# A change to a kernel

A Trainium2 kernel in raw Bass. Each change is traced through the code before it is run; then its result is given, and at the end why.

## The reference

~~~python
import numpy as np
import jax
import jax.numpy as jnp
def _softmax(x, axis=-1):
    return jax.nn.softmax(x, axis=axis)
def _gelu(x):
    return jax.nn.gelu(x, approximate=True)
def _silu(x):
    return jax.nn.silu(x)
def _sigmoid(x):
    return jax.nn.sigmoid(x)
def _layernorm(x, axis=-1, eps=1e-05):
    m = jnp.mean(x, axis=axis, keepdims=True)
    v = jnp.var(x, axis=axis, keepdims=True)
    return (x - m) / jnp.sqrt(v + eps)
def _scatter_add(tgt, idx, src, axis=0):
    return tgt.at[idx].add(src)
def _segment_sum(src, seg, n):
    return jax.ops.segment_sum(src, seg, n)
kernel_name = 'mk_xattn_ffn_d1_seqx_r4_490dae'
def setup_inputs(seed: int=0):
    np.random.seed(seed)
    _w = jnp.asarray
    def _rec_inputs():
        import jax
        import jax.numpy as jnp
        _rk = jax.random.key(seed)
        x = 7.22e-05 + 1 * jax.random.normal(jax.random.fold_in(_rk, 1), (2, 1024, 256), jnp.float32)
        _lenS = 1024 - jax.random.randint(jax.random.fold_in(_rk, 7), (2,), 0, max(1, 1024 // 4) + 1, jnp.int32)
        _lenS2 = 77 - jax.random.randint(jax.random.fold_in(_rk, 8), (2,), 0, max(1, 77 // 4) + 1, jnp.int32)
        _ctx_1024P = jax.random.normal(jax.random.fold_in(_rk, 11), (2, 16, 256), jnp.float32)
        _ctx_1024c = jax.random.dirichlet(jax.random.fold_in(_rk, 511), 0.3 * jnp.ones((16,), jnp.float32), (2, 77))
        _ctx_1024t = jnp.einsum('bsk,bkd->bsd', _ctx_1024c, _ctx_1024P)
        _ctx_1024t = _ctx_1024t * jax.lax.rsqrt(jnp.mean(jnp.square(_ctx_1024t)) + 1e-12) * 0.953939
        ctx_1024 = 0.000227908 + 0.99994 * (_ctx_1024t + 0.3 * jax.random.normal(jax.random.fold_in(_rk, 611), (2, 77, 256), jnp.float32))
        return (x, ctx_1024)
    x, ctx_1024 = _rec_inputs()
    def _L0_xattn_setup():
        import jax, jax.numpy as jnp
        import numpy as np
        EMBED_DIM = 256
        N_HEAD = 16
        HEAD_DIM = EMBED_DIM // N_HEAD
        key = jax.random.key(seed)
        k1, k2, k3, k4, k5, k6 = jax.random.split(key, 6)
        B, T, MEM = (4, 512, 64)
        x = jax.random.normal(k1, (B, T, EMBED_DIM), dtype=jnp.float32)
        ext_mem = jax.random.normal(k2, (B, MEM, EMBED_DIM), dtype=jnp.float32)
        W_attn = jax.random.normal(k3, (EMBED_DIM, 3 * EMBED_DIM), dtype=jnp.float32) / np.sqrt(EMBED_DIM)
        b_attn = jax.random.normal(k4, (3 * EMBED_DIM,), dtype=jnp.float32) * 0.02
        W_proj = jax.random.normal(k5, (EMBED_DIM, EMBED_DIM), dtype=jnp.float32) / np.sqrt(EMBED_DIM)
        b_proj = jax.random.normal(k6, (EMBED_DIM,), dtype=jnp.float32) * 0.02
        return {'x': x, 'ext_mem': ext_mem, 'W_attn': W_attn, 'b_attn': b_attn, 'W_proj': W_proj, 'b_proj': b_proj}
    _L0_xattn_all = _L0_xattn_setup()
    _L0_xattn_in = {k: v for k, v in _L0_xattn_all.items() if k in ('W_attn', 'b_attn', 'W_proj', 'b_proj')}
    del _L0_xattn_all
    def _L0_ffn_setup():
        import jax, jax.numpy as jnp
        import numpy as np
        EPS = 1e-06
        LN_EPS = 1e-05
        def _absmean_core(W):
            gamma = jnp.mean(jnp.abs(W)) + EPS
            Ws = W / gamma
            Wq = jnp.sign(Ws) * jnp.minimum(jnp.round(jnp.abs(Ws)), 1.0)
            return (Wq, gamma)
        @jax.custom_vjp
        def absmean(W):
            return _absmean_core(W)[0]
        def _absmean_fwd(W):
            Wq, gamma = _absmean_core(W)
            return (Wq, gamma)
        def _absmean_bwd(gamma, g):
            return (g / gamma,)
        absmean.defvjp(_absmean_fwd, _absmean_bwd)
        def layernorm(x, w, b, eps=LN_EPS):
            mu = jnp.mean(x, axis=-1, keepdims=True)
            var = jnp.mean((x - mu) ** 2, axis=-1, keepdims=True)
            return (x - mu) * jax.lax.rsqrt(var + eps) * w + b
        key = jax.random.key(seed)
        k1, k2, k3 = jax.random.split(key, 3)
        d, h = (256, 1024)
        B, T = (8, 512)
        return {'x': jax.random.normal(k1, (B, T, d), jnp.float32), 'W_fc': jax.random.normal(k2, (h, d), jnp.float32), 'ln_w': jnp.ones((h,), jnp.float32), 'ln_b': jnp.zeros((h,), jnp.float32), 'W_proj': jax.random.normal(k3, (d, h), jnp.float32)}
    _L0_ffn_all = _L0_ffn_setup()
    _L0_ffn_in = {k: v for k, v in _L0_ffn_all.items() if k in ('W_fc', 'ln_w', 'ln_b', 'W_proj')}
    del _L0_ffn_all
    return {'x': x, 'ctx_1024': ctx_1024, 'L0_xattn_W_attn': _L0_xattn_in['W_attn'], 'L0_xattn_b_attn': _L0_xattn_in['b_attn'], 'L0_xattn_W_proj': _L0_xattn_in['W_proj'], 'L0_xattn_b_proj': _L0_xattn_in['b_proj'], 'L0_ffn_W_fc': _L0_ffn_in['W_fc'], 'L0_ffn_ln_w': _L0_ffn_in['ln_w'], 'L0_ffn_ln_b': _L0_ffn_in['ln_b'], 'L0_ffn_W_proj': _L0_ffn_in['W_proj']}
def reference(x, ctx_1024, L0_xattn_W_attn, L0_xattn_b_attn, L0_xattn_W_proj, L0_xattn_b_proj, L0_ffn_W_fc, L0_ffn_ln_w, L0_ffn_ln_b, L0_ffn_W_proj):
    import jax
    import jax.numpy as jnp
    def _L0_xattn_ref(x, ext_mem, W_attn, b_attn, W_proj, b_proj):
        import jax, jax.numpy as jnp
        import numpy as np
        EMBED_DIM = 256
        N_HEAD = 16
        HEAD_DIM = EMBED_DIM // N_HEAD
        B, T, C = x.shape
        qkv = x @ W_attn + b_attn
        q, k, v = jnp.split(qkv, 3, axis=2)
        to_heads = lambda t: t.reshape(B, -1, N_HEAD, HEAD_DIM).transpose(0, 2, 1, 3)
        q, k, v = (to_heads(q), to_heads(k), to_heads(v))
        mem_k = to_heads(ext_mem)
        k = jnp.concatenate([mem_k, k], axis=2)
        v = jnp.concatenate([mem_k, v], axis=2)
        mem_len = k.shape[2] - T
        att = jnp.einsum('bhtd,bhsd->bhts', q, k) * (1.0 / np.sqrt(HEAD_DIM))
        causal = jnp.tril(jnp.ones((T, T), dtype=bool))
        full_mask = jnp.concatenate([jnp.ones((T, mem_len), dtype=bool), causal], axis=1)
        att = jnp.where(full_mask[None, None], att, -jnp.inf)
        att = jax.nn.softmax(att, axis=-1)
        y = jnp.einsum('bhts,bhsd->bhtd', att, v)
        y = y.transpose(0, 2, 1, 3).reshape(B, T, C)
        return y @ W_proj + b_proj
    def _L0_ffn_ref(x, W_fc, ln_w, ln_b, W_proj):
        import jax, jax.numpy as jnp
        import numpy as np
        EPS = 1e-06
        LN_EPS = 1e-05
        def _absmean_core(W):
            gamma = jnp.mean(jnp.abs(W)) + EPS
            Ws = W / gamma
            Wq = jnp.sign(Ws) * jnp.minimum(jnp.round(jnp.abs(Ws)), 1.0)
            return (Wq, gamma)
        @jax.custom_vjp
        def absmean(W):
            return _absmean_core(W)[0]
        def _absmean_fwd(W):
            Wq, gamma = _absmean_core(W)
            return (Wq, gamma)
        def _absmean_bwd(gamma, g):
            return (g / gamma,)
        absmean.defvjp(_absmean_fwd, _absmean_bwd)
        def layernorm(x, w, b, eps=LN_EPS):
            mu = jnp.mean(x, axis=-1, keepdims=True)
            var = jnp.mean((x - mu) ** 2, axis=-1, keepdims=True)
            return (x - mu) * jax.lax.rsqrt(var + eps) * w + b
        h = jnp.einsum('btd,hd->bth', x, absmean(W_fc))
        h = jax.nn.gelu(h, approximate=False)
        h = layernorm(h, ln_w, ln_b)
        return jnp.einsum('bth,dh->btd', h, absmean(W_proj))
    x = x + _L0_xattn_ref(_layernorm(x, axis=-1), ctx_1024, L0_xattn_W_attn, L0_xattn_b_attn, L0_xattn_W_proj, L0_xattn_b_proj)
    x = x + _L0_ffn_ref(_layernorm(x, axis=-1), L0_ffn_W_fc, L0_ffn_ln_w, L0_ffn_ln_b, L0_ffn_W_proj)
    return x
_drawn_inputs = setup_inputs
def setup_inputs(seed=0):
    import zlib
    import numpy as np
    out = dict(_drawn_inputs(seed))
    spreads = {'L0_ffn_ln_w': (1.0, 0.2), 'L0_ffn_ln_b': (0.0, 0.1)}
    factors = {'L0_xattn_b_attn': 3.191}
    for name, (base, spread) in spreads.items():
        noise = np.random.default_rng([zlib.crc32(name.encode()), seed]).standard_normal(out[name].shape)
        drawn = base * np.exp(spread * noise) if base else spread * noise
        out[name] = jnp.asarray(drawn.astype(out[name].dtype))
    for name, factor in factors.items():
        out[name] = (out[name] * factor).astype(out[name].dtype)
    return out
~~~

## The kernel

This version passes the check below. Parts that the changes do not touch are left out, as marked.

~~~python
from contextlib import ExitStack
import concourse.bass as bass
from concourse import mybir
F32 = mybir.dt.float32
BF16 = mybir.dt.bfloat16
F16 = mybir.dt.float16
ALU = mybir.AluOpType
ACT = mybir.ActivationFunctionType
AX = mybir.AxisListType
B, T, D = 2, 1024, 256
MEM = 77
NH, HD = 16, 16
H = 1024
P = 128
KD = D // P
HG = 4
GB = NH // HG
# ... lines 18 to 22 left out
CH = 512
NC = B * T // CH
CB = T // CH
TT = CH // P
HJ = H // P
LN_EPS = 1e-5
# ... lines 29 to 32 left out
KR = len(PAIRS) * HD
KM = KR + 3
# ... lines 35 to 41 left out
NS = len(STEPS)
# ... lines 43 to 64 left out
PRIME, DMA_PRIME = 1, 16
PB = 4
LAG = 2
def build(nc, x, ctx_in, w_attn, b_attn, w_proj, b_proj, w_fc, ln_w, ln_b, w_out, out):
# ... lines 69 to 78 left out
    with ExitStack() as es:
        def sb(name, shape, dt=F32):
            return es.enter_context(nc.sbuf_tensor(name, shape, dt))
        def sem(name):
            return es.enter_context(nc.semaphore(name))
        def sems(name, n):
            return [sem(f"{name}{i}") for i in range(n)]
        ps = es.enter_context(nc.psum_tensor("ps", [P, 8, CH], F32))
        ident = sb("ident", [P, P])
        identh = sb("identh", [P, P], BF16)
        identt = sb("identt", [P, P], F16)
        ones = sb("ones", [P, P])
        mean_w = sb("mean_w", [P, P])
        nhalf = sb("nhalf", [P, TT])
        wqkv = sb("wqkv", [P, KD, 3 * D])
        wpr = sb("wpr", [P, KD, D])
# ... lines 95 to 100 left out
        w2 = sb("w2", [P, HJ, D + 2])
        c1 = sb("c1", [P, D])
# ... lines 103 to 124 left out
        lnb_wide = stq_m[1][:, :, :].rearrange("p h s -> p (h s)")[:, 0:2 * HJ * P].bitcast(F32)
        lnb_wide = lnb_wide.rearrange("p (j m) -> p j m", m=P)
        x_a = [sb(f"x_a{i}", [P, TT, D]) for i in range(2)]
        xn = sb("xn", [P, TT, D])
        xnT = sb("xnT", [P, KD, CH])
        stats = sb("stats", [P, TT, 6])
        mv = sb("mv", [P, TT, 2])
# ... lines 132 to 134 left out
        resid = [sb(f"resid{i}", [P, CH]) for i in range(2)]
        vtile = [sb(f"vtile{i}", [P, NH, 2 * HD]) for i in range(2)]
        vctx = sb("vctx", [MEM, B, NH, 2 * HD])
# ... lines 138 to 144 stand in the diff
            words = a * b // (1 if dt == F32 else 2)
            v = v[:, first:first + words]
            return (v if dt == F32 else v.bitcast(dt)).rearrange("p (a b) -> p a b", b=b)
        yraw = room(stq_m[0], 0, (GB, CH))
        yn = room(stq_m[1], 0, (TT, D))
        ynT = room(stq_m[1], TT * D, (KD, CH))
        xb = room(stk_m[0], 0, (TT, D))
        x2 = room(stk_m[0], TT * D, (TT, D))
        x2c = room(stk_m[1], 0, (TT, D))
        o_t = room(stk_m[1], TT * D, (TT, D))
        hi = room(stq_e[1], 0, (KD, CH), F16)
        lo = room(stq_e[1], KD * CH // 2, (KD, CH), F16)
        g_lo = stk_e[0][:, :, :].rearrange("p h s -> p (h s)")[:, 0:HJ * CH].bitcast(F32)
        g_hi = stq_e[0][:, :, :].rearrange("p h s -> p (h s)")[:, 0:HJ * CH].bitcast(F32)
        gel = [(g_lo if j < HJ // 2 else g_hi)[:, (j % (HJ // 2)) * CH:(j % (HJ // 2) + 1) * CH] for j in range(HJ)]
        sq = probs
        tern_a = probs[0][:, :, :].rearrange("p h t -> p (h t)").bitcast(F16)[:, 0:HJ * D]
        tern_b = probs[1][:, :, :].rearrange("p h t -> p (h t)").bitcast(F16)
        tern_fcv = tern_b[:, 0:HJ * D].rearrange("p (j d) -> p j d", d=D)
# ... lines 164 to 174 stand in the diff
        w2_ready, cc_full, cc_read = sem("w2_ready"), sem("cc_full"), sem("cc_read")
        ctx_full, ctx_p1, ctx_p2, ctx_p3 = sem("ctx_full"), sem("ctx_p1"), sem("ctx_p2"), sem("ctx_p3")
        ctx_st, vctx_ready = sem("ctx_st"), sem("vctx_ready")
        x_ld = sems("x_ld", 2)
        ve_ready, rs_ready, xn_ready = sem("ve_ready"), sem("rs_ready"), sems("xn_ready", 2)
        xT_full, xT_evac = sem("xT_full"), sem("xT_evac")
        qk_full = sems("qk_full", 2)
        p1_ready, p2_ready, p3_ready = sems("p1_ready", 2), sems("p2_ready", 2), sems("p3_ready", 2)
        r_ready = sems("r_ready", 2)
        qk_st, v_full, v_ready, v_st = sems("qk_st", 2), sems("v_full", 2), sems("v_ready", 2), sems("v_st", 2)
        m_ld = sems("m_ld", 2)
        e_ld = sems("e_ld", 2)
        vs_ld = sems("vs_ld", 2)
        mx_full, mx_read = sems("mx_full", 2), sems("mx_read", 2)
        mp_ready, mt_full, mr_ready = sem("mp_ready"), sem("mt_full"), sem("mr_ready")
        mr_st, mr_ld = sem("mr_st"), sem("mr_ld")
        sc_full, pr_ready, sel_ready = sems("sc_full", 2), sems("pr_ready", 2), sems("sel_ready", 2)
# ... lines 192 to 204 stand in the diff
        CT = ps[:, 6, 0:B * KD * MEM]
        WT = ps[:, 7, :].bitcast(F16)
        SC = [ps[:, 0:2, :], ps[:, 2:4, :]]
# ... lines 208 to 217 stand in the diff
        def prime(eng, value, *signals):
            for signal in signals:
                eng.sem_inc(signal, value)
        def wait_apart(eng, signal, count):
            if not isinstance(count, int):
                count = eng.to_reg(count)
            eng.wait_ge(const_ready, 6)
            eng.wait_ge(signal, count)
        def wait_all(eng, *waits):
            waits = [(sig, count if isinstance(count, int) else eng.to_reg(count)) for sig, count in waits]
            for signal, count in waits:
                eng.wait_ge(signal, count)
        def occ(i, off):
            return i + off // 2
        @block.sync
        def _(sp):
            prime(sp, PRIME, *xn_ready, *sc_full, yt_full, xb_ready)
            sp.dma_start(raw_fc, w_fc.rearrange("(p j) d -> p j d", j=HJ)).then_inc(fc_ld, 16)
            sp.dma_start(raw_out, w_out.rearrange("(k p) h -> p k h", p=P)).then_inc(wo_ld, 16)
            sp.dma_start(lnw[:, :], ln_w.rearrange("(p j) -> p j", j=HJ)).then_inc(small_ld, 16)
            sp.dma_start(lnb[:, :], ln_b.rearrange("(p j) -> p j", j=HJ)).then_inc(small_ld, 16)
            for b in range(B):
                sp.dma_start(ctx_t[:, b, :], ctx_in[b]).then_inc(ctx_ld, 16)
# ... lines 241 to 244 left out
            sp.dma_start(wpr[:, :, :], w_proj.rearrange("(k p) n -> p k n", p=P)).then_inc(late_ld, 16)
# ... lines 246 to 253 left out
            with sp.Fori(0, B) as i:
# ... lines 255 to 257 left out
                for hf in range(CB):
                    n = 2 * i + hf
                    for m in range(2 * KD):
                        pb = m % 2
                        sp.wait_ge(p3_ready[pb], PRIME + 2 * n + m // 2 + 1)
                        dst = (q_st if m < KD else k_st)[2 * i + m % KD]
# ... lines 264 to 302 left out
            def slot(i, u, more_m, more_e):
# ... lines 304 to 313 left out
                sp.wait_ge(y_ready[0], PRIME + g + 1)
# ... lines 315 to 317 left out
                sp.wait_ge(y_ready[1], PRIME + g + 1)
                sp.dma_start(y_scr[g // GB, g % GB, :, CH:T], ystage[1][:, :]).then_inc(y_st[1], 16)
            with sp.Fori(0, NG // 2 - 1) as i:
                slot(i, 0, True, True)
                slot(i, 1, True, True)
            slot(NG // 2 - 1, 0, False, True)
            slot(NG // 2 - 1, 1, False, False)
# ... lines 325 to 342 stand in the diff
            pool.wait_ge(pool_own, 4)
            for t in (ident, identh, identt):
                pool.affine_select(out=t[:, :], in_=t[:, :], compare_op=ALU.not_equal, fill=1.0, base=0,
                                   pattern=[[-1, P]], channel_multiplier=1).then_inc(const_ready, 1)
            pool.affine_select(out=window[:, S - P:S], in_=window[:, S - P:S], compare_op=ALU.is_ge, fill=BIG,
                               base=0, pattern=[[-1, P]], channel_multiplier=1).then_inc(const_ready, 1)
            pool.memset(ones[:, :], 1.0).then_inc(const_ready, 1)
            pool.memset(nhalf[:, :], -0.5).then_inc(pool_own, 1)
            pool.memset(mean_w[:, :], 1.0 / (H * D)).then_inc(const_ready, 1)
            for par in range(2):
                pool.memset(vtile[par][:, :, HD:2 * HD], 1.0).then_inc(ones_ready, 1)
# ... lines 354 to 360 stand in the diff
                               ctx_p[:, 1, :, :].rearrange("p m t -> p (m t)"), ALU.subtract).then_inc(ctx_p3, 1)
            with pool.Fori(0, B) as i:
                for hf in range(CB):
                    n = 2 * i + hf
                    pool.wait_ge(ve_ready, n + 1)
                    pool.tensor_tensor(rs[:, :], ve[:, :], nhalf[:, :], ALU.pow).then_inc(rs_ready, 1)
                    for m in range(2 * KD):
                        pb = m % 2
                        pool.wait_ge(p2_ready[pb], 2 * n + m // 2 + 1)
                        pool.tensor_tensor(parts[pb][:, 2, :], resid[pb][:, :], parts[pb][:, 1, :],
                                           ALU.subtract).then_inc(p3_ready[pb], 1)
            def slot(i, u):
                g = 2 * i + u
                for s, (c, j, col, tok, w) in enumerate(STEPS):
# ... lines 375 to 378 left out
                    for k in range(2):
                        wait_apart(pool, pr_ready[k], PRIME + NS * g + s + 1)
                        part = probs[(NS * u + s) % PB][0:rows, 2 * k:2 * k + 2, a:a + dw]
                        pool.affine_select(out=part, in_=part, compare_op=ALU.is_ge, fill=0.0,
                                           base=tok + a + MEM - P * j, pattern=[[0, 2], [1, dw]],
                                           channel_multiplier=-1).then_inc(sel_ready[k], 1)
            with pool.Fori(0, NG // 2) as i:
                slot(i, 0)
# ... lines 387 to 412 stand in the diff
            act.activation(ctx_p[:, 0, :, :].rearrange("p m t -> p (m t)"), CT, ACT.Copy).then_inc(ctx_p1, 1)
            for r in range(2 * KD):
                act.wait_ge(wt_full, r + 1)
                k = r % KD
                src = WT.rearrange("p (j c) -> p j c", c=P)
                dst = fcT[:, k, :, :] if r < KD else wT[:, :, k * P:(k + 1) * P]
# ... lines 419 to 425 stand in the diff
                    n = 2 * i + hf
                    for k in range(KD):
                        if k == 0:
                            act.wait_ge(xT_full, PRIME + n + 1)
                            act.wait_ge(v_full[1], PRIME + 2 * n)
                        act.activation(xnT[:, k, :], XT[:, k, :], ACT.Copy).then_inc(xT_evac, 1)
                    for m in range(2 * KD):
                        pb, use = m % 2, 2 * n + m // 2
                        act.wait_ge(qk_full[pb], use + 1)
                        act.wait_ge(qk_st[pb], DMA_PRIME + 16 * use)
                        act.activation(parts[pb][:, 0, :], QK[pb], ACT.Identity, bias=bqk[:, m:m + 1])\
                            .then_inc(p1_ready[pb], 1)
            def slot(i, u):
                g = 2 * i + u
                def save(c):
                    act.wait_ge(pv_done, PB + NS * g + CEND[c] + 1)
                    act.wait_ge(y_st[c], DMA_PRIME + 16 * g)
                    act.activation(ystage[c][:, :], ACC, ACT.Copy).then_inc(y_ready[c], 1)
                for s, (c, j, col, tok, w) in enumerate(STEPS):
                    rows = P if j < KB - 1 else LAST
                    for k in range(2):
                        act.wait_ge(sc_full[k], PRIME + NS * g + s + 1)
                        act.wait_ge(pv_done, NS * g + s + 1)
                        act.activation(probs[(NS * u + s) % PB][0:rows, 2 * k:2 * k + 2, 0:w], SC[k][0:rows, :, 0:w],
                                       ACT.Exp, scale=HD ** -0.5).then_inc(pr_ready[k], 1)
                    if s == CEND[0] + LAG:
                        save(0)
                save(1)
            with act.Fori(0, NG // 2) as i:
# ... lines 455 to 476 stand in the diff
                own[0] += 1
                ins.then_inc(signal, 1)
                dve.wait_ge(signal, own[0])
            for par in range(2):
                dve.memset(stk_e[par][KR:KM, :, :], 1.0).then_inc(ones_ready, 1)
            dve.wait_ge(ctx_ld, 16 * B)
            dve.tensor_copy(vctx[:, :, :, 0:HD], ctx_t[:, :, :].rearrange("p b (h d) -> p b h d", d=HD))\
# ... lines 484 to 486 left out
            chain(dve.tensor_tensor(ctx_r[:, :], CT, flat[0], ALU.subtract))
# ... lines 488 to 583 left out
            dve.wait_ge(ones_ready, 7)
            max_pass(0, None)
            with dve.Fori(0, NG // 2 - 1) as i:
                for u in range(2):
# ... lines 588 to 658 stand in the diff
                for k in range(KD):
                    m = b * KD + k
                    ins = pe.transpose(CT[:, m * MEM:(m + 1) * MEM], ctx_t[:, b, k * P:(k + 1) * P],
                                       ident[0:MEM, 0:MEM])
            ins.then_inc(ctx_full, 1)
            pe.wait_ge(abs_ready, 2)
            pe.matmul(VV[0][:, 0:2], mean_w[:, :], gam[:, 0:2], start=True, stop=True).then_inc(gam_full, 1)
            for r in range(2 * KD):
# ... lines 667 to 669 left out
                for j in range(HJ):
                    src = tern_fcv[:, j, k * P:(k + 1) * P] if r < KD else tern_outv[:, k, j:H:HJ]
                    ins = pe.transpose(WT[:, j * P:(j + 1) * P], src, identt[:, :])
# ... lines 673 to 675 left out
            for which in range(2):
                for j in range(HJ):
                    lhs, rhs = (ones[:, :], w2[:, j, 0:D]) if which == 0 else (lnb_wide[:, j, :], wT[:, j, :])
                    ins = pe.matmul(VV[which], lhs, rhs, start=(j == 0), stop=(j == HJ - 1))
# ... lines 680 to 718 left out
            def slot(i, u, more):
# ... lines 720 to 740 left out
                for s, (c, j, col, tok, w) in enumerate(STEPS):
# ... lines 742 to 744 left out
                    for k in range(2):
                        pe.wait_ge(pr_ready[k], PRIME + NS * g + s)
                        for h in (2 * k, 2 * k + 1):
                            ins = pe.matmul(SC[k][0:rows, h % 2, 0:w], stk_e[u][0:KM, h, j * P:j * P + rows],
# ... lines 749 to 761 left out
            for nu in range(NU):
                max_heads(0, 0, nu, range(HG))
                if nu == UA + 1:
                    turn_rows(0)
            pe.wait_ge(ones_ready, 7)
            with pe.Fori(0, NG // 2 - 1) as i:
                slot(i, 0, True)
                slot(i, 1, True)
            slot(NG // 2 - 1, 0, True)
# ... lines 771 to 804 stand in the diff
                    for k in range(KD):
                        for part in (hi, lo):
# ... lines 807 to 828 stand in the diff
    import numpy as _np
    import concourse.bacc as _bacc
# ... lines 831 to 842 left out
~~~

## The check

Each version is built for the chip and then run in the instruction-level simulator with its race detector on. The run must end, and the outputs must be finite and agree with the reference within bounds. A version can fail by a data race, a semaphore race, a deadlock, NaN or inf, wrong values, a read of memory that it has not written, or a refusal by the build. The simulator fills memory that was never written with NaN and refuses most reads of bytes that still belong to an earlier tile.

## Change 1, to the kernel above

~~~diff
--- before.py
+++ after.py
@@ -138,7 +138,7 @@
         ctx_t = sb("ctx_t", [MEM, B, D])
         ctx_p = sb("ctx_p", [P, 3, B * KD, MEM], BF16)
         ctx_r = sb("ctx_r", [P, B * KD * MEM])
-        rden = [sb(f"rden{i}", [P, NH]) for i in range(2)]
+        rden = [sb(f"rden{i}", [P, 2 * NH]) for i in range(2)]
         def room(t, first, shape, dt=F32):
             v = t[:, :, :].rearrange("p a b -> p (a b)").bitcast(F32)
             a, b = shape
@@ -164,11 +164,14 @@
         tern_outv = tern_b[:, HJ * D:2 * HJ * D].rearrange("p (k h) -> p k h", h=H)
         ssq2 = sb("ssq2", [P, CH])
         ssq = sb("ssq", [P, CH])
-        fst = sb("fst", [P, 8])
-        t1 = sb("t1", [P, D])
+        moments = [sb(f"moments{i}", [P, 2, 2]) for i in range(2)]
+        msq = [sb(f"msq{i}", [P, 2]) for i in range(2)]
+        ve_h = [sb(f"ve_h{i}", [P, 2]) for i in range(2)]
+        rs_h = [sb(f"rs_h{i}", [P, 2]) for i in range(2)]
+        t1 = sb("t1", [P, 2, D])
         fc_ld, wo_ld, small_ld, qkvw_ld = sem("fc_ld"), sem("wo_ld"), sem("small_ld"), sem("qkvw_ld")
         late_ld, ctx_ld = sem("late_ld"), sem("ctx_ld")
-        dve_w, dve_a, dve_b, dve_c, pool_own = sem("dve_w"), sem("dve_a"), sem("dve_b"), sem("dve_c"), sem("pool_own")
+        dve_w, dve_a, dve_b, pool_own = sem("dve_w"), sem("dve_a"), sem("dve_b"), sem("pool_own")
         const_ready, ones_ready = sem("const_ready"), sem("ones_ready")
         abs_ready, gam_full = sem("abs_ready"), sem("gam_full")
         tern_ready, wt_full, wt_read = sem("tern_ready"), sem("wt_full"), sem("wt_read")
@@ -192,13 +195,14 @@
         pv_done = sem("pv_done")
         y_ready, y_st = sems("y_ready", CB), sems("y_st", CB)
         c_ld, x3_ld, xb_ready = sem("c_ld"), sem("x3_ld"), sem("xb_ready")
-        yt_full, yn_ready = sem("yt_full"), sems("yn_ready", 2)
-        big_full, ynT_ready, hi_ready, lo_ready = sem("big_full"), sem("ynT_ready"), sem("hi_ready"), sem("lo_ready")
-        pj_full, x2_ready, x2c_ready = sem("pj_full"), sems("x2_ready", 2), sem("x2c_ready")
-        ve3, rs3, xn3 = sem("ve3"), sem("rs3"), sem("xn3")
-        fc_full, gel_ready, sq_ready, ssq_ready = sem("fc_full"), sem("gel_ready"), sem("sq_ready"), sem("ssq_ready")
-        fo_full, ve4, rs4 = sems("fo_full", 2), sem("ve4"), sem("rs4")
-        o_ready, o_st = sems("o_ready", 2), sem("o_st")
+        yt_full, yn_ready, dve_y = sem("yt_full"), sem("yn_ready"), sem("dve_y")
+        at_full, ynT_ready = sem("at_full"), sem("ynT_ready")
+        pj_full, x2_ready, dve_x, x2c_ready = sem("pj_full"), sem("x2_ready"), sem("dve_x"), sem("x2c_ready")
+        ve3, rs3, xn3, ln_full = sem("ve3"), sem("rs3"), sem("xn3"), sem("ln_full")
+        hi_ready, lo_ready = sem("hi_ready"), sem("lo_ready")
+        fc_full, gel_ready, sq_ready, ssq_ready = sem("fc_full"), sem("gel_ready"), sems("sq_ready", 2), sem("ssq_ready")
+        fo_full, fo_read, dve_e, ve4, rs4 = sem("fo_full"), sem("fo_read"), sem("dve_e"), sem("ve4"), sem("rs4")
+        o_ready, o_st = sem("o_ready"), sem("o_st")
         XT = ps[:, 0:2, :]
         QK = [ps[:, 2, :], ps[:, 3, :]]
         VV = [ps[:, 4, 0:D], ps[:, 5, 0:D]]
@@ -208,10 +212,10 @@
         MX = [ps[:, 4, :], ps[:, 5, :]]
         ACC = ps[:, 6, :]
         MT = ps[0:3 * HG * TT, 7, 0:P // 2].bitcast(BF16)
-        YT = [ps[:, 0, :], ps[:, 1, :]]
-        BIGT = ps[:, 2:4, :]
+        YT = [ps[:, 0:2, :], ps[:, 2:4, :]]
+        AT, LN = ps[:, 0:2, :], ps[:, 2:4, :]
         FC = [ps[:, 4, :], ps[:, 5, :]]
-        FO = [ps[:, 6, 0:D + 2], ps[:, 7, 0:D + 2]]
+        FO = ps[:, 6:8, :]
         block = es.enter_context(nc.Block())
         def two_halves(i):
             return [(hf, 2 * i + hf) for hf in range(2)]
@@ -325,18 +329,26 @@
             for c in range(CB):
                 sp.wait_ge(y_st[c], DMA_PRIME + 16 * NG)
             y_ch = y_scr.rearrange("b g p (c t) -> b c p g t", c=CB)
-            with sp.Fori(0, NC) as n:
-                sp.wait_ge(yt_full, PRIME + TT * n)
+            def load(n):
+                if not isinstance(n, int) or n > 0:
+                    sp.wait_ge(yt_full, 2 * n)
                 sp.dma_start(yraw[:, :, :], y_ch[n // CB, n % CB]).then_inc(c_ld, 16)
-                sp.wait_ge(xb_ready, PRIME + n)
+                if not isinstance(n, int) or n > 0:
+                    sp.wait_ge(xb_ready, n)
                 sp.dma_start(x_a[0][:, :, :], x_ch[n]).then_inc(x3_ld, 16)
-                for k in range(2):
-                    sp.wait_ge(o_ready[k], PRIME + 2 * n + 2)
+            def store(n):
+                sp.wait_ge(o_ready, TT * n + TT)
                 sp.dma_start(out_ch[n], o_t[:, :, :]).then_inc(o_st, 16)
+            load(0)
+            load(1)
+            with sp.Fori(2, NC) as n:
+                load(n)
+                store(n - 2)
+            store(NC - 2)
+            store(NC - 1)
             sp.wait_ge(o_st, DMA_PRIME + 16 * NC)
         @block.gpsimd
         def _(pool):
-            prime(pool, PRIME, *x2_ready, *o_ready)
             for t in (ident, identh, identt):
                 pool.memset(t[:, :], 0.0).then_inc(pool_own, 1)
             pool.memset(window[:, :], 0.0).then_inc(pool_own, 1)
@@ -354,7 +366,7 @@
             pool.memset(vctx[:, :, :, HD:2 * HD], 1.0).then_inc(vctx_ready, 1)
             for c in range(CB):
                 pool.memset(mpart[c][:, :, :, :], LOWEST).then_inc(ones_ready, 1)
-            pool.memset(w2[:, :, D:D + 2], 1.0).then_inc(ones_ready, 1)
+            pool.memset(w2[:, :, D:D + 2], 1.0 / H).then_inc(ones_ready, 1)
             pool.wait_ge(pool_own, 5)
             pool.wait_ge(ctx_p2, 1)
             pool.tensor_tensor(ctx_p[:, 2, :, :].rearrange("p m t -> p (m t)"), ctx_r[:, :],
@@ -387,26 +399,45 @@
                 slot(i, 1)
             pool.wait_ge(late_ld, 32)
             pool.wait_ge(cc_read, 2)
-            with pool.Fori(0, NC) as n:
+            def with_bias(n):
                 pool.wait_ge(x3_ld, 16 * n + 16)
-                pool.wait_ge(x2_ready[0], PRIME + 2 * n)
-                pool.wait_ge(x2_ready[1], PRIME + 2 * n)
+                if not isinstance(n, int):
+                    pool.wait_ge(x2_ready, 2 * n)
                 pool.tensor_tensor(xb[:, :, :], x_a[0][:, :, :],
                                    bpr[:, :].rearrange("p (o d) -> p o d", o=1).to_broadcast([P, TT, D]),
                                    ALU.add).then_inc(xb_ready, 1)
+            def deviations(n):
                 pool.wait_ge(ve3, n + 1)
                 pool.tensor_tensor(rs[:, :], ve[:, :], nhalf[:, :], ALU.pow).then_inc(rs3, 1)
-                pool.wait_ge(o_ready[0], PRIME + 2 * n)
-                pool.wait_ge(o_ready[1], PRIME + 2 * n)
+            def hidden_deviations(n, pair):
+                pool.wait_ge(ve4, 2 * n + pair + 1)
+                pool.tensor_tensor(rs_h[pair][:, :], ve_h[pair][:, :], nhalf[:, 0:2], ALU.pow).then_inc(rs4, 1)
+            def squares(n):
+                for j in range(HG):
+                    pool.wait_ge(gel_ready, HJ * n + j + 1)
+                    pool.tensor_tensor(sq[0][:, j, :], gel[j], gel[j], ALU.mult).then_inc(sq_ready[0], 1)
+            def with_c2(n):
+                if not isinstance(n, int):
+                    pool.wait_ge(o_ready, TT * n)
                 pool.tensor_tensor(x2c[:, :, :], x2[:, :, :],
                                    c2[:, :].rearrange("p (o d) -> p o d", o=1).to_broadcast([P, TT, D]),
                                    ALU.add).then_inc(x2c_ready, 1)
-                for tt in range(TT):
-                    pool.wait_ge(ve4, TT * n + tt + 1)
-                    pool.tensor_tensor(fst[:, 6:7], fst[:, 5:6], nhalf[:, 0:1], ALU.pow).then_inc(rs4, 1)
+            with_bias(0)
+            deviations(0)
+            squares(0)
+            with_c2(0)
+            with pool.Fori(1, NC) as n:
+                with_bias(n)
+                hidden_deviations(n - 1, 0)
+                deviations(n)
+                hidden_deviations(n - 1, 1)
+                squares(n)
+                with_c2(n)
+            hidden_deviations(NC - 1, 0)
+            hidden_deviations(NC - 1, 1)
         @block.scalar
         def _(act):
-            prime(act, PRIME, *v_full, ssq_ready)
+            prime(act, PRIME, *v_full)
             prime(act, PB, pv_done)
             prime(act, DMA_PRIME, *qk_st, *y_st)
             act.wait_ge(ctx_full, 1)
@@ -419,7 +450,7 @@
                 act.activation(dst, src, ACT.Copy).then_inc(wt_read, 1)
             for which, dst in enumerate((c1, c2)):
                 act.wait_ge(cc_full, which + 1)
-                act.activation(dst[:, :], VV[which], ACT.Copy).then_inc(cc_read, 1)
+                act.activation(dst[:, :], VV[which], ACT.Copy, scale=(-1.0, 1.0)[which]).then_inc(cc_read, 1)
             act.wait_ge(qkvw_ld, 48)
             with act.Fori(0, B) as i:
                 for hf in range(CB):
@@ -455,22 +486,21 @@
                 slot(i, 0)
                 slot(i, 1)
             with act.Fori(0, NC) as n:
-                act.wait_ge(big_full, 2 * n + 1)
+                act.wait_ge(at_full, n + 1)
                 for k in range(KD):
-                    act.activation(ynT[:, k, :], BIGT[:, k, :], ACT.Copy).then_inc(ynT_ready, 1)
-                act.wait_ge(big_full, 2 * n + 2)
+                    act.activation(ynT[:, k, :], AT[:, k, :], ACT.Copy).then_inc(ynT_ready, 1)
+                act.wait_ge(ln_full, n + 1)
                 for k in range(KD):
-                    act.activation(hi[:, k, :], BIGT[:, k, :], ACT.Copy).then_inc(hi_ready, 1)
+                    act.activation(hi[:, k, :], LN[:, k, :], ACT.Copy).then_inc(hi_ready, 1)
                 for j in range(HJ):
                     act.wait_ge(fc_full, HJ * n + j + 1)
                     act.activation(gel[j], FC[j % 2], ACT.Gelu).then_inc(gel_ready, 1)
-                act.wait_ge(ssq_ready, PRIME + n)
-                for j in range(HJ):
+                for j in range(HG, HJ):
                     act.wait_ge(gel_ready, HJ * n + j + 1)
-                    act.activation(sq[j // HG][:, j % HG, :], gel[j], ACT.Square).then_inc(sq_ready, 1)
+                    act.activation(sq[1][:, j % HG, :], gel[j], ACT.Square).then_inc(sq_ready[1], 1)
         @block.vector
         def _(dve):
-            prime(dve, PRIME, xT_full, *p3_ready, x2c_ready, xn3)
+            prime(dve, PRIME, xT_full, *p3_ready)
             prime(dve, DMA_PRIME, *v_st, o_st)
             own = [0]
             def chain(ins, signal=dve_w):
@@ -588,71 +618,87 @@
                     max_pass(2 * i + u + 1, CB * (2 * i + u) + 1)
             max_pass(NG - 1, CB * (NG - 2) + 1)
             rows_out(CB * (NG - 1) + 1)
-            with dve.Fori(0, NC) as n:
-                per_n = TT + 2 * TT + 1 + 5 * TT
-                base = per_n * n
-                cnt = [0]
-                def mark(ins):
-                    cnt[0] += 1
-                    ins.then_inc(dve_c, 1)
-                    return base + cnt[0]
+            def normalise(n):
+                for pair in range(2):
+                    tiles = slice(2 * pair, 2 * pair + 2)
+                    dve.wait_ge(yt_full, 2 * n + pair + 1)
+                    y4 = YT[pair].rearrange("p t (h r) -> p (t h) r", r=2 * HD)
+                    dve.reciprocal(rden[pair][:, :], y4[:, :, HD]).then_inc(dve_y, 1)
+                    dve.wait_ge(dve_y, 2 * n + pair + 1)
+                    dve.tensor_tensor(yn[:, tiles, :].rearrange("p t (h d) -> p (t h) d", d=HD), y4[:, :, 0:HD],
+                                      rden[pair][:, :].rearrange("p (h o) -> p h o", o=1).to_broadcast([P, 2 * NH, HD]),
+                                      ALU.mult).then_inc(yn_ready, 1)
+            def second_norm(n):
+                dve.wait_ge(xb_ready, n + 1)
+                if not isinstance(n, int):
+                    dve.wait_ge(x2c_ready, n)
+                for pair in range(2):
+                    tiles = slice(2 * pair, 2 * pair + 2)
+                    dve.wait_ge(pj_full, 2 * n + pair + 1)
+                    dve.tensor_tensor(x2[:, tiles, :], FC[pair].rearrange("p (t d) -> p t d", d=D), xb[:, tiles, :],
+                                      ALU.add).then_inc(x2_ready, 1)
+                    dve.wait_ge(x2_ready, 2 * n + pair + 1)
+                    for tt in range(2 * pair, 2 * pair + 2):
+                        dve.bn_stats(stats[:, tt, :], x2[:, tt, :]).then_inc(dve_x, 1)
+                wait_apart(dve, dve_x, 2 * TT * n + TT)
                 for tt in range(TT):
-                    yb = tt % 2
-                    dve.wait_ge(yt_full, PRIME + TT * n + tt + 1)
-                    y4 = YT[yb].rearrange("p (h r) -> p h r", r=2 * HD)
-                    dve.wait_ge(dve_c, mark(dve.reciprocal(rden[yb][:, :], y4[:, :, HD])))
-                    dve.tensor_tensor(yn[:, tt, :].rearrange("p (h d) -> p h d", d=HD), y4[:, :, 0:HD],
-                                      rden[yb][:, :].rearrange("p (h o) -> p h o", o=1).to_broadcast([P, NH, HD]),
-                                      ALU.mult).then_inc(yn_ready[yb], 1)
-                dve.wait_ge(xb_ready, PRIME + n + 1)
-                dve.wait_ge(x2c_ready, PRIME + n)
-                for tt in range(TT):
-                    yb = tt % 2
-                    dve.wait_ge(pj_full, TT * n + tt + 1)
-                    dve.tensor_tensor(x2[:, tt, :], FC[yb][:, 0:D], xb[:, tt, :], ALU.add).then_inc(x2_ready[yb], 1)
-                    dve.wait_ge(x2_ready[yb], PRIME + 2 * n + tt // 2 + 1)
-                    v = mark(dve.bn_stats(stats[:, tt, :], x2[:, tt, :]))
-                    wait_apart(dve, dve_c, v)
-                    last = mark(dve.bn_aggr(mv[:, tt, :], stats[:, tt, :]))
-                dve.wait_ge(dve_c, last)
-                dve.wait_ge(xn3, PRIME + TT * n)
+                    dve.bn_aggr(mv[:, tt, :], stats[:, tt, :]).then_inc(dve_x, 1)
+                dve.wait_ge(dve_x, 2 * TT * n + 2 * TT)
                 dve.tensor_scalar(ve[:, :], mv[:, :, 1], LN_EPS, None, ALU.add).then_inc(ve3, 1)
                 dve.wait_ge(rs3, n + 1)
                 for tt in range(TT):
                     dve.tensor_scalar(xn[:, tt, :], x2[:, tt, :], mv[:, tt, 0:1], rs[:, tt:tt + 1],
                                       ALU.subtract, ALU.mult).then_inc(xn3, 1)
+            def low_parts(n):
                 for k in range(KD):
                     dve.wait_ge(hi_ready, KD * n + k + 1)
-                    dve.tensor_tensor(lo[:, k, :], BIGT[:, k, :], hi[:, k, :], ALU.subtract).then_inc(lo_ready, 1)
-                dve.wait_ge(sq_ready, HJ * n + HJ // 2)
-                mark(dve.tensor_reduce(ssq[:, :], sq[0][:, :, :].rearrange("p j t -> p t j"), AX.X, ALU.add))
-                dve.wait_ge(sq_ready, HJ * n + HJ)
-                dve.tensor_reduce(ssq2[:, :], sq[1][:, :, :].rearrange("p j t -> p t j"), AX.X, ALU.add)\
-                    .then_inc(ssq_ready, 1)
-                dve.wait_ge(x2c_ready, PRIME + n + 1)
-                dve.wait_ge(o_st, DMA_PRIME + 16 * n)
-                for tt in range(TT):
-                    fb = tt % 2
-                    dve.wait_ge(fo_full[fb], 2 * n + tt // 2 + 1)
-                    v = mark(dve.tensor_scalar(fst[:, 0:2], FO[fb][:, D:D + 2], 1.0 / H, None, ALU.mult))
-                    dve.wait_ge(dve_c, v)
-                    v = mark(dve.tensor_tensor(fst[:, 2:3], fst[:, 0:1], fst[:, 0:1], ALU.mult))
-                    mark(dve.tensor_scalar(fst[:, 3:4], fst[:, 0:1], -1.0, None, ALU.mult))
-                    dve.wait_ge(dve_c, v)
-                    v = mark(dve.tensor_tensor(fst[:, 4:5], fst[:, 1:2], fst[:, 2:3], ALU.subtract))
-                    dve.wait_ge(dve_c, v)
-                    dve.tensor_scalar(fst[:, 5:6], fst[:, 4:5], LN_EPS, None, ALU.add).then_inc(ve4, 1)
-                    v = mark(dve.scalar_tensor_tensor(t1[:, :], c1[:, :], fst[:, 3:4], FO[fb][:, 0:D],
-                                                      ALU.mult, ALU.add))
-                    dve.wait_ge(dve_c, v)
-                    dve.wait_ge(rs4, TT * n + tt + 1)
-                    dve.scalar_tensor_tensor(o_t[:, tt, :], t1[:, :], fst[:, 6:7], x2c[:, tt, :],
-                                             ALU.mult, ALU.add).then_inc(o_ready[fb], 1)
-                    dve.wait_ge(o_ready[fb], PRIME + 2 * n + tt // 2 + 1)
-                assert cnt[0] == per_n, (cnt[0], per_n)
+                    dve.tensor_tensor(lo[:, k, :], LN[:, k, :], hi[:, k, :], ALU.subtract).then_inc(lo_ready, 1)
+            def sum_squares(n, half):
+                dve.wait_ge(sq_ready[half], HG * n + HG)
+                dve.tensor_reduce((ssq, ssq2)[half][:, :], sq[half][:, :, :].rearrange("p j t -> p t j"), AX.X,
+                                  ALU.add).then_inc(ssq_ready, 1)
+            def finish(n, pair):
+                if pair == 0:
+                    dve.wait_ge(x2c_ready, n + 1)
+                    dve.wait_ge(o_st, DMA_PRIME + 16 * n)
+                dve.wait_ge(fo_full, 2 * n + pair + 1)
+                own_base = 6 * n + 3 * pair
+                dve.tensor_copy(moments[pair][:, :, :], FO[:, :, D:D + 2]).then_inc(dve_e, 1)
+                dve.wait_ge(dve_e, own_base + 1)
+                dve.tensor_tensor(msq[pair][:, :], moments[pair][:, :, 0], moments[pair][:, :, 0], ALU.mult)                    .then_inc(dve_e, 1)
+                dve.scalar_tensor_tensor(t1[:, 0, :], c1[:, :], moments[pair][:, 0, 0:1], FO[:, 0, 0:D],
+                                         ALU.mult, ALU.add).then_inc(dve_e, 1)
+                dve.wait_ge(dve_e, own_base + 2)
+                dve.scalar_tensor_tensor(ve_h[pair][:, :], moments[pair][:, :, 1], LN_EPS, msq[pair][:, :],
+                                         ALU.add, ALU.subtract).then_inc(ve4, 1)
+                dve.scalar_tensor_tensor(t1[:, 1, :], c1[:, :], moments[pair][:, 1, 0:1], FO[:, 1, 0:D],
+                                         ALU.mult, ALU.add).then_inc(fo_read, 1)
+                dve.wait_ge(dve_e, own_base + 3)
+                dve.wait_ge(rs4, 2 * n + pair + 1)
+                dve.scalar_tensor_tensor(o_t[:, 2 * pair, :], t1[:, 0, :], rs_h[pair][:, 0:1], x2c[:, 2 * pair, :],
+                                         ALU.mult, ALU.add).then_inc(o_ready, 1)
+                dve.wait_ge(fo_read, PRIME + 2 * n + pair + 1)
+                dve.scalar_tensor_tensor(o_t[:, 2 * pair + 1, :], t1[:, 1, :], rs_h[pair][:, 1:2],
+                                         x2c[:, 2 * pair + 1, :], ALU.mult, ALU.add).then_inc(o_ready, 1)
+                dve.wait_ge(o_ready, TT * n + 2 * pair + 2)
+            normalise(0)
+            second_norm(0)
+            low_parts(0)
+            sum_squares(0, 0)
+            with dve.Fori(1, NC) as n:
+                normalise(n)
+                sum_squares(n - 1, 1)
+                finish(n - 1, 0)
+                second_norm(n)
+                low_parts(n)
+                finish(n - 1, 1)
+                sum_squares(n, 0)
+            sum_squares(NC - 1, 1)
+            finish(NC - 1, 0)
+            finish(NC - 1, 1)
         @block.tensor
         def _(pe):
-            prime(pe, PRIME, xT_evac, *r_ready, *v_ready, *pr_ready, *y_ready, *yn_ready, lo_ready)
+            prime(pe, PRIME, xT_evac, *r_ready, *v_ready, *pr_ready, *y_ready, fo_read)
             pe.wait_ge(const_ready, 6)
             pe.wait_ge(ctx_ld, 16 * B)
             for b in range(B):
@@ -771,34 +817,42 @@
             slot(NG // 2 - 1, 1, False)
             pe.wait_ge(late_ld, 32)
             pe.wait_ge(y_ready[1], PRIME + NG)
-            with pe.Fori(0, NC) as n:
+            def turn_attention(n):
                 pe.wait_ge(c_ld, 16 * n + 16)
+                if not isinstance(n, int):
+                    pe.wait_ge(lo_ready, KD * n)
                 for tt in range(TT):
-                    pe.wait_ge(yn_ready[tt % 2], PRIME + 2 * n + tt // 2)
                     for gg in range(GB):
-                        ins = pe.transpose(YT[tt % 2][:, gg * P:(gg + 1) * P], yraw[:, gg, tt * P:(tt + 1) * P],
-                                           ident[:, :])
-                    ins.then_inc(yt_full, 1)
-                pe.wait_ge(lo_ready, PRIME + KD * n)
+                        ins = pe.transpose(YT[tt // 2][:, tt % 2, gg * P:(gg + 1) * P],
+                                           yraw[:, gg, tt * P:(tt + 1) * P], ident[:, :])
+                    if tt % 2 == 1:
+                        ins.then_inc(yt_full, 1)
+            def turn_features(n):
                 for tt in range(TT):
-                    pe.wait_ge(yn_ready[tt % 2], PRIME + 2 * n + tt // 2 + 1)
+                    if tt % 2 == 0:
+                        pe.wait_ge(yn_ready, 2 * n + tt // 2 + 1)
                     for k in range(KD):
-                        ins = pe.transpose(BIGT[:, k, tt * P:(tt + 1) * P], yn[:, tt, k * P:(k + 1) * P], ident[:, :])
-                ins.then_inc(big_full, 1)
+                        ins = pe.transpose(AT[:, k, tt * P:(tt + 1) * P], yn[:, tt, k * P:(k + 1) * P], ident[:, :])
+                ins.then_inc(at_full, 1)
+            def project(n):
                 pe.wait_ge(ynT_ready, KD * n + KD)
+                if not isinstance(n, int):
+                    pe.wait_ge(gel_ready, HJ * n)
                 for tt in range(TT):
-                    pe.wait_ge(x2_ready[tt % 2], PRIME + 2 * n + tt // 2)
                     for k in range(KD):
-                        ins = pe.matmul(FC[tt % 2][:, 0:D], ynT[:, k, tt * P:(tt + 1) * P], wpr[:, k, :],
-                                        start=(k == 0), stop=(k == KD - 1))
-                    ins.then_inc(pj_full, 1)
+                        ins = pe.matmul(FC[tt // 2][:, (tt % 2) * D:(tt % 2 + 1) * D], ynT[:, k, tt * P:(tt + 1) * P],
+                                        wpr[:, k, :], start=(k == 0), stop=(k == KD - 1), skip_group_check=True)
+                    if tt % 2 == 1:
+                        ins.then_inc(pj_full, 1)
+            def turn_norm(n):
                 for tt in range(TT):
-                    pe.wait_ge(xn3, PRIME + TT * n + tt + 1)
+                    pe.wait_ge(xn3, TT * n + tt + 1)
                     for k in range(KD):
-                        ins = pe.transpose(BIGT[:, k, tt * P:(tt + 1) * P], xn[:, tt, k * P:(k + 1) * P], ident[:, :])
-                ins.then_inc(big_full, 1)
+                        ins = pe.transpose(LN[:, k, tt * P:(tt + 1) * P], xn[:, tt, k * P:(k + 1) * P], ident[:, :])
+                ins.then_inc(ln_full, 1)
+            def hidden(n):
                 pe.wait_ge(hi_ready, KD * n + KD)
-                pe.wait_ge(lo_ready, PRIME + KD * n + KD)
+                pe.wait_ge(lo_ready, KD * n + KD)
                 for j in range(HJ):
                     if j >= 2:
                         pe.wait_ge(gel_ready, HJ * n + j - 1)
@@ -807,22 +861,44 @@
                             ins = pe.matmul(FC[j % 2], fcT[:, k, j, :], part[:, k, :],
                                             start=(k == 0 and part is hi), stop=(k == KD - 1 and part is lo))
                     ins.then_inc(fc_full, 1)
-                pe.wait_ge(gel_ready, HJ * n + HJ)
-                for pair in range(TT // 2):
-                    for fb in range(2):
-                        tt = 2 * pair + fb
-                        pe.wait_ge(o_ready[fb], PRIME + 2 * n + pair)
-                        for j in range(HJ):
-                            pe.matmul(FO[fb][:, 0:D + 1], gel[j][:, tt * P:(tt + 1) * P], w2[:, j, 0:D + 1],
-                                      start=(j == 0), stop=(j == HJ - 1), skip_group_check=True)
-                    pe.wait_ge(ssq_ready, PRIME + n + 1)
-                    pe.wait_ge(dve_c, (8 * TT + 1) * n + 3 * TT + 1)
-                    for fb in range(2):
-                        tt = 2 * pair + fb
-                        pe.matmul(FO[fb][:, D + 1:D + 2], ssq[:, tt * P:(tt + 1) * P], ones[:, 0:1],
-                                  start=False, stop=False, skip_group_check=True)
-                        pe.matmul(FO[fb][:, D + 1:D + 2], ssq2[:, tt * P:(tt + 1) * P], ones[:, 0:1],
-                                  start=False, stop=True, skip_group_check=True).then_inc(fo_full[fb], 1)
+            def second(n, tt):
+                if tt == 0:
+                    pe.wait_ge(gel_ready, HJ * n + HJ)
+                if tt % 2 == 0:
+                    pe.wait_ge(fo_read, PRIME + 2 * n + tt // 2)
+                for j in range(HJ):
+                    pe.matmul(FO[:, tt % 2, 0:D + 1], gel[j][:, tt * P:(tt + 1) * P], w2[:, j, 0:D + 1],
+                              start=(j == 0), stop=(j == HJ - 1), skip_group_check=True)
+            def mean_squares(n, pair):
+                if pair == 0:
+                    pe.wait_ge(ssq_ready, 2 * n + 2)
+                for t in range(2):
+                    tt = 2 * pair + t
+                    for half, part in enumerate((ssq, ssq2)):
+                        ins = pe.matmul(FO[:, t, D + 1:D + 2], part[:, tt * P:(tt + 1) * P], w2[:, 0, D:D + 1],
+                                        start=False, stop=(half == 1), skip_group_check=True)
+                ins.then_inc(fo_full, 1)
+            turn_attention(0)
+            turn_features(0)
+            project(0)
+            turn_norm(0)
+            hidden(0)
+            with pe.Fori(1, NC) as n:
+                turn_attention(n)
+                second(n - 1, 0)
+                turn_features(n)
+                second(n - 1, 1)
+                mean_squares(n - 1, 0)
+                project(n)
+                second(n - 1, 2)
+                second(n - 1, 3)
+                mean_squares(n - 1, 1)
+                turn_norm(n)
+                hidden(n)
+            for pair in range(2):
+                second(NC - 1, 2 * pair)
+                second(NC - 1, 2 * pair + 1)
+                mean_squares(NC - 1, pair)
 _INS = ["x", "ctx_1024", "L0_xattn_W_attn", "L0_xattn_b_attn", "L0_xattn_W_proj", "L0_xattn_b_proj",
         "L0_ffn_W_fc", "L0_ffn_ln_w", "L0_ffn_ln_b", "L0_ffn_W_proj"]
 def kernel(**inputs):
~~~

### Trace

1. Hunks in order.
- `rden` grows to `[P, 2 * NH]`.
- `fst` gives way to per-pair `moments`, `msq`, `ve_h`, `rs_h`; `t1` becomes `[P, 2, D]`; `dve_c` goes.
- Stage-three semaphores are renamed, and most of their primes go.
- `YT[0]`/`AT` share banks 0-1, `YT[1]`/`LN` share banks 2-3, `FO` is banks 6-7.
- SP splits into `load` and `store`, with stores two trips behind.
- Pool: `w2` columns D.. become 1/H; Pool takes four squares and the `ve_h` powers.
- ACT negates `c1`, keeps squares 4-7.
- DVE and PE become a software pipeline with a prologue, `Fori(1, NC)` and an epilogue. NC = 4, TT = 4, KD = 2, HJ = 8.

2. Shapes. `YT[pair]` is [128, 2, 512]; splitting 512 as 16 by 32 and merging (t h) is uniform at step 32, so `y4[:, :, HD]` has 32 columns, the new `rden` width. `yn[:, tiles, :]` merges to 32 by 16. A VectorE read over two banks is allowed by the Trainium skill's page on advanced engine details. `moments` receives a [128, 2, 2] copy. SBUF growth is about 1.2 KiB per partition, mostly `t1`.

3. Arithmetic. Column D of `w2` is 1/H, so `second` gives the mean and `mean_squares`, with `w2[:, 0, D:D + 1]`, gives E[g²]. `ve_h` is (E[g²] + eps) − mean². `c1` is copied with scale −1, so `c1*mean + FO` subtracts mean times c1. The result times `rs_h` plus `x2c` is the old formula.

4. Does the mean-square column accumulate on stale data? For each bank, `second` at j = 0 has start=True, which clears the bits of the whole bank. `mean_squares` then writes D+1 with start=False twice: overwrite, then add. In `project`, two groups share bank 4, but the tt = 0 group is finished before tt = 1 starts. Both close.

5. Can the pipeline hang? At n = 1, PE `turn_attention(1)` needs c_ld 32; `load(1)` needs yt_full 2 and xb_ready 1, both from the prologue. DVE `normalise(1)` then frees `sum_squares(0,1)`, giving ssq_ready 2, so `mean_squares(0,0)` gives fo_full 1. `finish(0,0)` needs x2c_ready 1, o_st 16 (primed) and rs4 1; Pool reaches `hidden_deviations(0,0)` after `with_bias(1)`, which needs x2_ready 2. `second(0,2)` needs fo_read 2, produced in `finish(0,0)`. `second_norm(1)` needs pj_full 3-4 and rs3 2; Pool's `deviations(1)` follows the power just served. `finish(0,1)` needs fo_full 2, from `mean_squares(0,1)` before `turn_norm(1)`, and rs4 2. `with_c2(1)` needs o_ready 4, which `finish(0,1)` supplies. No cycle.

6. Stores. At SP n = 2, `load(2)` needs yt_full 4 and xb_ready 2, then `store(0)` needs o_ready 4. DVE `finish(1,0)` in trip 2 waits o_st 32, met by `store(0)`. In trip 3, `finish(2,0)` waits 48, met by `store(1)` after `load(3)`. In the epilogue `finish(3,0)` waits 64, met by `store(2)` on o_ready 12. The last wait is 80 = 16 + 64. Each DMA on c_ld, x3_ld and o_st is issued only after its predecessor was consumed or awaited, so counts do not mix.

7. The removed `dve.wait_ge(xn3, ...)`: can Pool overwrite `rs` while `xn` of the previous trip reads it? `low_parts(n-1)` waits hi_ready, ACT issued that after `ln_full`, and PE had waited for all four xn3 increments. The removed wait is covered transitively, as are `xn` and `mv`.

8. Bank reuse. `turn_features(n)` writes banks 0-1 after yn_ready 2n+1, when `YT[0]` has been read; DVE may still read banks 2-3. `turn_attention(n)` waits lo_ready 2n, so `LN` is drained, and `ynT_ready` was waited in `project(n-1)`, so `AT` is drained. `lo` k = 0 reads bank 2 while `hi` k = 1 reads bank 3. `project(n)` waits gel_ready 8n before reusing `FC`. For n = 0 the final y_ready and yn_ready come before the new writes.

9. SBUF reuse. `gel` of trip n is written after fc_full of trip n, which PE issues after every `second(n-1, ·)` and after ssq_ready 2n, so Pool's and ACT's squares have read it. `ssq` is rewritten after `finish(n-1,1)`, which waited fo_full 2n. `x2` waits x2c_ready n; `xb` waits x2_ready 2n; `x2c` waits o_ready 4n. `t1` and `rs_h` are covered by the o_ready wait at the end of `finish`.

10. Does `fo_read` cover both reads of `FO`? The copy is waited through dve_e. The `t1[:, 0, :]` operation carries only dve_e, and the next DVE operations are `ve_h` and `t1[:, 1, :]` with fo_read. PE `second(n-1,2)` waits only fo_read before overwriting bank 6. The VectorE queue is strict FIFO on the Trainium skill's TensorE page, and its VectorE page describes a drain between operations while warning that an unheld next operation may start early. Here a whole operation and a wait on dve_e stand between the two.

11. Is in-order completion visible elsewhere? The wait on `own_base + 2` could be met by `t1[:, 0, :]` in place of `msq` if completions swapped. The old code had that exact form: a mark on fst 2:3, another on fst 3:4, then a wait for the first count, and it passed with semaphore races checked. So DVE increments are taken in order, which makes fo_read follow the bank-6 read. The old extra PE wait on `dve_c` for `ssq` leaves some doubt.

12. Counts: fo_read is primed once by PE and waited as PRIME + 2n + pair; dve_e adds 3 per pair against 6n + 3*pair; dve_x adds 8 per trip. All agree.

13. Forecast: orders, counts and arithmetic hold. The riskiest new access is PE overwriting `FO` bank 6 after `t1[:, 0, :]`; it is closed by `pe.wait_ge(fo_read, PRIME + 2 * n + tt // 2)` given in-order VectorE completion. If that is not granted, a data race would be the first failure. A pass is the more likely result.

Verdict before the run: it passes the check (chance of passing: 69 in 100).

### Result

The version produced NaN or inf.

~~~text
NonfiniteError: rden0 has 224 nonfinite elements, 0.341796875%
~~~

## Trying a fix

The message names `rden0`, the output of the reciprocal in `normalise` for pair 0, and puts 224 nonfinite elements in it. The SP block still runs `prime(sp, PRIME, *xn_ready, *sc_full, yt_full, xb_ready)`, so `yt_full` starts at 1. The change rewrote the DVE wait from `PRIME + TT * n + tt + 1` to `2 * n + pair + 1`. For `normalise(0)`, pair 0, the target is 1, which the prime alone meets. The reciprocal thus reads banks 0-1 before `turn_attention(0)` has put the denominators there. Every later `yt_full` wait, SP's included, is one increment early. `xb_ready` has the same slip: `second_norm(0)` waits for 1, and `load(1)` too. A repair must make counts and starting values agree. Dropping both names from the one prime does so for all consumers; adding PRIME would touch four waits.

~~~diff
--- before.py
+++ after.py
@@ -236,5 +236,5 @@
         @block.sync
         def _(sp):
-            prime(sp, PRIME, *xn_ready, *sc_full, yt_full, xb_ready)
+            prime(sp, PRIME, *xn_ready, *sc_full)
             sp.dma_start(raw_fc, w_fc.rearrange("(p j) d -> p j d", j=HJ)).then_inc(fc_ld, 16)
             sp.dma_start(raw_out, w_out.rearrange("(k p) h -> p k h", p=P)).then_inc(wo_ld, 16)
~~~

With both semaphores starting at 0, `normalise(0)` waits for the first pair's transposes, `second_norm(0)` for `xb`, and `load(1)` for both pairs and the bias sum. The prologue supplies every count, so no deadlock is expected. The other printed primes match their waits: `fo_read` and `o_st` keep theirs. The remaining risk is a fault hidden so far, mainly PE overwriting bank 6 on `fo_read` alone, which rests on in-order VectorE completion. Chance of passing: 83 in 100.

The patched version passed the check.

The run bears out that the leftover primes were the fault: the one on `yt_full` explains the message about `rden0`, and the run does not test the one on `xb_ready` apart from it. The patched version was not run on a chip. The patch cures the fault and gives up only overlap that was never safe. Adding `PRIME` to the four waits would also do. The cause misreads "224": its percentage counts 65536 broadcast reads, 128·32·16, while `rden0` holds 4096 elements, so 14 stored values were nonfinite. The passing run, with the race detector on, does test the bank 6 doubt.

## Why change 1 failed

A prime counts toward every wait on its semaphore, so a wait that is meant to see real increments must add it to its target. A target may leave it out only where the slack is meant, as in `act.wait_ge(pv_done, NS * g + s + 1)`, where the prime `PB` stands for the free buffers. The old kernel added the prime for these two semaphores, with `PRIME + TT * n + tt + 1` and `PRIME + n + 1`. What the banks held is not shown.

A chip would be harmed: the Trainium skill's architecture page says engines synchronise only through semaphores, so this read can take wrong data, and it may collide with PE in a bank.

The trace in hindsight. Step 12 is right about the counts it checks, but it checks only `fo_read`, `dve_e` and `dve_x`. Step 13 then concludes that "orders, counts and arithmetic hold", which is false. Step 1 had noted that most primes go, without asking which remain. The SP block's `prime` line is printed in the kernel and untouched by the diff; setting it beside `dve.wait_ge(yt_full, 2 * n + pair + 1)` shows the first wait already met.

Step 5 credits `yt_full` 2 and `xb_ready` 1 to the prologue; the prime supplies one of each. Step 6's claim that each DMA is issued only after its predecessor was consumed or awaited is false for `x3_ld` for the same reason. Step 8 is right that `yn_ready` follows the DVE's read of `YT[0]`, but it does not ask whether that read follows the transposes. Step 9 is right that `xb` is overwritten only after `x2_ready` 2n, but it leaves the read side unchecked: at n = 0 `dve.wait_ge(xb_ready, n + 1)` can pass before `with_bias(0)` has written `xb`.

The `FO` doubts of steps 10 and 11 concern lines that the patched version keeps, and it passes.

To carry over. When a change strips a priming constant from waits, list every `prime` call, including those outside the diff, and check for each semaphore that its primed value and all its wait counts changed together.
